# A change to a kernel

A Trainium2 kernel in raw Bass. Each change is traced through the code before it is run; then its result is given, and at the end why.

## The inputs

From the reference program:

~~~python
kernel_name = 'mk_seq_postln_d2_jaxref_r8_7fea7b'
~~~

The reference program's inputs, by name, type and shape:

~~~text
L0_attn_x: float32 [8, 256, 256]
L0_attn_in_proj_w: float32 [768, 256]
L0_attn_in_proj_b: float32 [768]
L0_attn_short_w: float32 [768, 1, 3]
L0_attn_short_b: float32 [768]
L0_attn_mlp_w0: float32 [64, 3]
L0_attn_mlp_b0: float32 [64]
L0_attn_sin_freq: float32 [1, 64]
L0_attn_mlp_w1: float32 [64, 64]
L0_attn_mlp_b1: float32 [64]
L0_attn_mlp_w2: float32 [64, 64]
L0_attn_mlp_b2: float32 [64]
L0_attn_mlp_w3: float32 [256, 64]
L0_attn_filter_bias: float32 [256]
L0_attn_out_proj_w: float32 [256, 256]
L0_attn_out_proj_b: float32 [256]
L0_ffn_W1: float32 [1024, 256]
L0_ffn_W2: float32 [256, 1024]
L0_ffn_W3: float32 [1024, 256]
L1_attn_Wq: float32 [256, 256]
L1_attn_Wk: float32 [256, 64]
L1_attn_Wv: float32 [256, 64]
L1_attn_Wo: float32 [256, 256]
L1_ffn_w_gate: float32 [256, 64]
L1_ffn_w_shared_up: float32 [256, 128]
L1_ffn_w_shared_down: float32 [64, 256]
L1_ffn_w_up: float32 [64, 256, 64]
L1_ffn_w_down: float32 [64, 32, 256]
~~~

## The kernel

This version passes the check below. Parts that the changes do not touch are left out, as marked.

~~~python
from contextlib import ExitStack
import concourse.bass as bass
from concourse import mybir
F32 = mybir.dt.float32
F32R = mybir.dt.float32r
BF16 = mybir.dt.bfloat16
U32 = mybir.dt.uint32
I32 = mybir.dt.int32
ALU = mybir.AluOpType
ACT = mybir.ActivationFunctionType
AX_X = mybir.AxisListType.X
P = 128
NB, L, D = 8, 256, 256
TOK = NB * L
LT = L // P
# ... lines 16 to 23 left out
E, EH, HS = 64, 32, 64
TOPK, CAP = 6, 128
EPT = P // EH
ET = E // EPT
# ... lines 28 to 33 left out
ROUND = 12582912.0
MLP_COLS = (64, 128, 192, 448, 452, 708, 964)
EW = 3 * D + P
NSLOT = E * CAP
CODE, GATE, DEST = D, D + 8, D + 14
RW = D + 20
NOWHERE = 1 << 20
# ... lines 41 to 46 stand in the diff
                 out):
    with ExitStack() as ctx:
        layers_memory = ExitStack()
        def sb(name, shape, dt=F32):
            return layers_memory.enter_context(nc.sbuf_tensor(name, shape, dt))
        def lent(name, shape, dt=F32):
            with nc.sbuf_tensor(name, shape, dt) as buffer:
# ... lines 54 to 58 left out
        xtok = keep_sb("xtok", [P, NB * LT, D])
# ... lines 60 to 63 left out
        scratch = keep_sb("scratch", [P, 1])
# ... lines 65 to 73 left out
        before = keep_sb("before", [P, E], BF16)
# ... lines 75 to 81 left out
        dests_both = keep_sb("dests", [P, 2, LT, TOPK])
# ... lines 83 to 125 left out
        slot_int, own_int, dest_int = x3s[:, 0, 0:E].bitcast(I32), x3s[:, 0, E:2 * E].bitcast(I32), \
            x3s[:, 1, 0:LT * TOPK].bitcast(I32)
# ... lines 128 to 162 left out
        def d_sb(name, shape, dt=F32):
            return keep_sb("mix_" + name, shape, dt)
        wex = d_sb("wex", [P, ET + 1, 3 * D])
        hshared = d_sb("hshared", [HS, TOK])
        gshared = d_sb("gshared", [HS, RTOK])
        vshared = d_sb("vshared", [HS, RTOK])
        gx = d_sb("gx", [P, XBUF, EPT, RW])
        gxT = d_sb("gxT", [P, 2, 2, 2 * D])
        gth = d_sb("gth", [P, 2, CAP])
        gh = d_sb("gh", [P, 2, CAP])
        gy = d_sb("gy", [P, YBUF, EPT, D])
        mine = d_sb("mine", [P, ET, EPT, TOPK])
        both = d_sb("both", [P, ET, EPT, 2, TOPK])
        gate_dest = d_sb("gate_dest", [P, ET, EPT, 2])
        where = d_sb("where", [P, ET, EPT], U32)
# ... lines 178 to 183 stand in the diff
        ps = ctx.enter_context(nc.psum_tensor("ps", [P, 8, 512], F32))
        bank = [ps[:, n, :] for n in range(8)]
        s_mat, s_filt, s_conv, s_u, s_wout, s_x, s_xT, s_w2l, s_wc = (sem("s_" + n) for n in (
            "mat", "filt", "conv", "u", "wout", "x", "xT", "w2l", "wc"))
        s_wb = [sem("s_w1"), sem("s_w3")]
        s_zero, s_sent, s_wex = sem("s_zero"), sem("s_sent"), sem("s_wex")
# ... lines 190 to 192 left out
        s_back = [sem(f"s_back{n}") for n in range(KBUF)]
        s_out = [sem(f"s_out{n}") for n in range(2)]
# ... lines 195 to 201 left out
        i_ids = sem("i_ids")
        i_pads = sem("i_pads")
        i_bout = sem("i_bout")
        names = """a_full a_free a_u a_conv a_vT a_vtok a_Vr a_Yr a_Yi a_yx a_ln a_x1hi a_x1T a_dve a_pool a_var
                   a_rstd a_kept a_Vi b_full b_free b_th b_g b_h b_ln b_x2T b_dve b_pool b_var b_rstd
                   b_kept c_qv c_sq c_ms c_rs c_q c_v c_qt c_qtc c_ktc c_s c_p c_pv c_y c_den c_ssum c_yn c_wo c_ss
# ... lines 208 to 214 stand in the diff
                self.eng, self.s, self.per, self.n = eng, s, per, 0
            def begin(self, b):
                if self.n and self.per is None:
                    self.per = self.n
                self.b, self.n = b, 0
            def link(self, ins):
# ... lines 221 to 224 left out
        def at(eng, name, b, k, per):
            eng.wait_ge(S[name], b * per + k)
        def ago(eng, name, b, k, per):
            if not (isinstance(b, int) and b == 0):
                eng.wait_ge(S[name], (b - 1) * per + k)
        def hold():
            nc.vector.memset(scratch[:, :], 0.0)
        def tiles(b):
            return bass.ds(b * LT, LT)
        def toks(b):
            return bass.ds(b * L, L)
        def halves(t):
            return t.rearrange("p (a n) -> p a n", a=2)
        ORDER = """R.ln1 R.ln2 A.u0 B.up0 C.qv A.u1 R.tr B.up1 A.u2 R.logit B.up2 B.up3 C.q A.vT B.up4
                   B.up5 A.real C.qt A.imag S.send B.up6 C.s0 B.up7 C.s1 A.mix C.p0 C.s2 R.route B.down0 B.down1
                   A.back C.p1 A.out C.s3 C.p2 C.p3 A.ln1 A.ln2 B.down2 C.den B.down3 B.ln1 C.spread
                   B.ln2 A.tr R.pos R.slot C.out0 C.out1 C.square B.tr""".split()
        FIRST = """F.0 A.u0 F.1 F.2 A.u1 F.3 A.u2 A.vT F.4 A.real F.5 F.6 A.imag A.mix A.back A.out A.ln1
                   A.ln2 A.tr F.7""".split()
        LAST_BUT_ONE = """R.ln1 B.up0 C.qv B.up1 B.up2 B.up3 R.ln2 S.send R.tr R.logit C.q B.up4 C.qt B.up5
                          B.up6 C.s0 C.s1 C.p0 C.s2 R.route B.up7 B.down0 B.down1 C.p1 C.s3 C.p2 C.p3
                          C.den B.down2 B.down3 C.spread B.ln1 R.pos R.slot C.out0 C.out1 B.ln2 C.square
                          B.tr""".split()
        LAST = """R.ln1 C.qv R.ln2 R.tr R.logit R.route R.pos C.q S.send H.0 C.qt C.s0 C.s1 C.p0 C.s2 H.1 C.p1 R.slot
                  T.send C.s3 C.p2 C.p3 C.den C.spread H.2 C.out0 C.out1 C.square""".split()
        LAST_ROUTING = "R.ln1 R.ln2 R.tr R.logit R.route R.pos R.slot T.send H.3".split()
        def layers(eng, steps, after_first=None):
# ... lines 252 to 262 left out
            with eng.Fori(4, NB) as i:
                turn(i, i - 1, i - 2, i - 3, i - 4)
            turn(None, NB - 1, NB - 2, NB - 3, NB - 4, LAST_BUT_ONE)
            turn(None, None, NB - 1, NB - 2, NB - 3, LAST)
            turn(None, None, None, NB - 1, None, LAST_ROUTING)
        def sent_before(eng, b):
            if not (isinstance(b, int) and b == 0):
                eng.wait_ge(s_sent, b * 16 * LT * TOPK)
        def first_two_through(eng):
            at(eng, "a_kept", NB - 1, 1, 1)
            at(eng, "b_kept", NB - 1, 1, 1)
            at(eng, "b_x2T", NB - 1, 1, 1)
# ... lines 275 to 278 left out
        def _(sp):
            sp.dma_start(mlp_sb, mlp).then_inc(s_filt, 16)
            sp.dma_start(decay_sb[:, :, :], decay).then_inc(s_filt, 16)
            sp.dma_start(ident_sb[:, :], ident_in).then_inc(s_mat, 16)
            sp.dma_start(mats_sb[:, :, :], mats).then_inc(s_mat, 16)
            sp.dma_start(w2_sb[:, :, :], w2).then_inc(s_w2l, 16)
            sp.dma_start(bout[:, :], b_out).then_inc(s_x, 16)
            sp.dma_start(xtok[:, :, :], x).then_inc(s_x, 16)
            for q, src in enumerate((w1, w3)):
                sp.dma_start(w13raw[:, q, :, :], src).then_inc(s_wb[q], 16)
            for dst, src in ((wqv_sb[:, :, :], wqv), (wg_sb[:, :, :], wgate)):
                sp.dma_start(dst, src).then_inc(s_wc, 16)
            heads = wo.rearrange("(m a s) g d -> a s m g d", m=2, a=2)
            for g in range(2):
                for i in range(4):
                    n = (4 * g + i) * DH
                    sp.dma_start(wo_sb[n:n + DH, :, :], heads[i // 2, 0:DH, :, i % 2 * 2 + g, :]).then_inc(s_wc, 16)
            sp.wait_ge(i_zero, 1)
            zero = send[:, LT - 1, :]
            sp.dma_start(xdisp.rearrange("(p r) w -> p r w", p=P),
                         zero.unsqueeze(1).broadcast_to([P, NSLOT // P, RW])).then_inc(s_zero, 16)
            sp.dma_start(routed.rearrange("(p r) w -> p r w", p=P),
                         zero[:, 0:D].unsqueeze(1).broadcast_to([P, TOK * TOPK // P, D])).then_inc(s_zero, 16)
            first_two_through(sp)
            sp.dma_start(wex[:, ET, :], wexp[ET, :, 0:3 * D]).then_inc(s_wexs, 16)
            sp.dma_start(wex[:, 0:ET, :], wexp[0:ET, :, 0:3 * D].rearrange("j p w -> p j w")).then_inc(s_wex, 16)
            sp.wait_ge(s_sent, NB * 16 * LT * TOPK)
            for j in range(GROUPS):
                if j >= XBUF:
                    sp.wait_ge(s_gy[(j - XBUF) % YBUF], 16 * EPT * ((j - XBUF) // YBUF + 1))
                rows = xdisp[j * EPT * CAP:(j + 1) * EPT * CAP, :].rearrange("(e p) w -> p e w", p=P)
                sp.dma_start(gx[:, j % XBUF, :, :], rows).then_inc(s_gx[j % XBUF], 16)
            for n in range(YBUF):
# ... lines 312 to 319 stand in the diff
                sp.wait_ge(s_out[n], 16 * (NB // 2))
        @block.scalar
        def _(act):
            act.dma_start(conv_sb[:, :], conv).then_inc(s_conv, 16)
            act.dma_start(xT0[:, :, 0:L], xT[:, :, 0:L]).then_inc(s_u, 16)
            act.dma_start(win[:, :, :], w_in).then_inc(s_u, 16)
            act.dma_start(wout[:, :, :], w_out).then_inc(s_wout, 16)
# ... lines 327 to 334 left out
            def a_u(b, part):
                at(act, "a_full", b, part + 1, 9)
                ago(act, "a_yx" if part == 2 else "a_vT", b, 1, 1)
                for q in range(2):
                    m = 4 - 2 * part + q
                    nc.scalar.activation(u[:, m, 2:L + 2], halves(bank[0])[:, q, :], ACT.Identity,
                                         bias=bin_sb[:, m:m + 1])
                    last = nc.scalar.activation(uc[:, m, :], halves(bank[0])[:, q, :], ACT.Identity,
                                                bias=bias2[:, m:m + 1], scale=sw[:, 2, m:m + 1])
                last.then_inc(S["a_u"], 1)
            def a_vtok(b):
                at(act, "a_full", b, 4, 9)
                nc.scalar.activation(vtok[:, :, :], halves(bank[0]), ACT.Copy).then_inc(S["a_vtok"], 1)
            def a_spec(b, k):
                at(act, "a_full", b, 5 + k, 9)
                ago(act, "a_Yr", b, 1, 1)
                ago(act, "a_Yi", b, 1, 1)
                nc.scalar.activation((Vr, Vi)[k][:, :, :], halves(bank[0]), ACT.Copy)\
                    .then_inc(S[("a_Vr", "a_Vi")[k]], 1)
            def a_x1T(b):
                at(act, "a_full", b, 9, 9)
                ago(act, "b_full", b, 8, 10)
                nc.scalar.activation(x1hi[:, :, :], halves(bank[0]), ACT.Copy).then_inc(S["a_x1hi"], 1)
            def b_th(b, h):
# ... lines 359 to 361 left out
                else:
                    ago(act, "b_g", b, h + 7, 8)
                nc.scalar.activation(th[:, h % 2, :], bank[1 + h % 2][:, 0:L], ACT.Tanh, scale=0.5)\
                    .then_inc(S["b_th"], 1)
            def b_x2T(b):
                at(act, "b_full", b, 10, 10)
                ago(act, "c_qv", b, 1, 1)
                nc.scalar.activation(x2T[:, :, :], halves(bank[2]), ACT.Copy).then_inc(S["b_x2T"], 1)
# ... lines 370 to 398 left out
            def c_ss(b):
                at(act, "c_wo", b, 1, 1)
                at(act, "c_ms", b, 1, 1)
                for t in range(LT):
                    last = nc.scalar.activation(sq[:, t, 0:D], halves(bank[5])[:, t, :], ACT.Square,
                                                scale=D ** -0.5)
                last.then_inc(S["c_ss"], 1)
            def c_ynT(b):
                at(act, "c_back", b, 1, 1)
                nc.scalar.activation(ynT[:, :, :], halves(bank[6]), ACT.Copy).then_inc(S["c_ynT"], 1)
            def c_x3(b):
                at(act, "c_tr", b, 1, 1)
                nc.scalar.activation(x3s[:, :, :], halves(bank[5]), ACT.Copy).then_inc(S["c_x3"], 1)
# ... lines 412 to 418 left out
            def c_sc(b):
                at(act, "c_lg", b, 1, 1)
                ago(act, "c_pick", b, 1, 1)
                nc.scalar.activation(rep[:, :, :], bank[5][:, 0:LT * E].rearrange("p (t e) -> p t e", t=LT),
                                     ACT.Tanh, scale=0.5).then_inc(S["c_sc"], 1)
            def h_act(r):
# ... lines 425 to 427 left out
                ago(act, "h_h", r, 1, 1)
                nc.scalar.activation(gshared[:, :], bank[r % 2][0:HS, :], ACT.Tanh, scale=0.5).then_inc(S["h_th"], 1)
                nc.scalar.activation(vshared[:, :], bank[r % 2][HS:2 * HS, :], ACT.Copy).then_inc(S["h_v"], 1)
# ... lines 431 to 445 left out
            def g_tanh(j):
# ... lines 447 to 449 left out
                nc.scalar.activation(gth[:, j % 2, :], bank[j % 2][:, 0:CAP], ACT.Tanh, scale=0.5)\
                    .then_inc(S["g_th"], 1)
            def g_rows(j):
# ... lines 453 to 456 left out
                for i in (0, 1):
                    last = nc.scalar.activation(gy[:, j % YBUF, i, :], bank[4 + i][:, 0:D], ACT.Copy,
                                                scale=gate_dest[:, j, i, 0:1])
                last.then_inc(S["g_ya"], 1)
            g_half(0)
            for j in range(GROUPS):
                if j + 1 < GROUPS:
                    g_half(j + 1)
                g_tanh(j)
                if j:
# ... lines 467 to 472 stand in the diff
        def _(pe):
            mm, tr = nc.tensor.matmul, nc.tensor.transpose
            ident = ident_sb[:, :]
            def f_pe(k):
                if k == 0:
                    pe.wait_ge(s_filt, 32)
                    mm(bank[3][0:FO, 0:L], m0, pos_sb, start=True, stop=True).then_inc(i_pe, 1)
                elif k < 3:
                    pe.wait_ge(i_act, k)
                    mm(bank[3][0:FO, 0:L], (m1, m2)[k - 1], hf, start=True, stop=True).then_inc(i_pe, 1)
                elif k == 3:
                    pe.wait_ge(i_act, 3)
                    for t in range(LT):
                        last = mm(halves(bank[3])[:, t, :], hf[:, t * P:(t + 1) * P], m3, start=True, stop=True)
                    last.then_inc(i_pe, 1)
                else:
                    pe.wait_ge(i_dve, 20)
                    pe.wait_ge(s_mat, 32)
                    for q, (first, wide) in enumerate((("cos_t", "cos_w"), ("msin_t", "msin_w"))):
                        view = halves(bank[1 + q])
                        mm(view[:, 0, :], mat[first], taps[:, 0, :], start=True, stop=True)
                        mm(view[:, 1, :], mat[first], taps[:, 1, :], start=True, stop=False)
                        last = mm(view[:, 1, :], mat[wide], taps[:, 0, :], start=False, stop=True)
                    last.then_inc(i_pe, 1)
            def hadamard():
                pe.wait_ge(i_w2, 6)
                for q in range(HT // 2):
                    mm(bank[4 + q][:, :], mat["had"], w2_tmp[:, 2 * q:2 * q + 2, :].rearrange("p a d -> p (a d)"),
# ... lines 501 to 504 left out
            def a_u(b, part):
# ... lines 506 to 508 left out
                for q in range(2):
                    m = 4 - 2 * part + q
                    for c in range(DT):
                        last = mm(halves(bank[0])[:, q, :], win[:, c, m * P:(m + 1) * P], xT0[:, c, toks(b)],
                                  start=c == 0, stop=c == DT - 1)
                last.then_inc(S["a_full"], 1)
            def a_wait(b, k):
                name, n, per = (("a_x1T", 1, 1), ("a_u", 1, 3), ("a_u", 2, 3), ("a_u", 3, 3), ("a_vtok", 1, 1),
                                ("a_Vr", 1, 1), ("a_Vi", 1, 1), ("a_yx", 1, 1), ("a_free", 1, 1))[k]
                (ago if k == 0 else at)(pe, name, b, n, per)
# ... lines 519 to 677 left out
            def c_pos(b):
# ... lines 679 to 687 left out
                mm(bank[7][:, E:2 * E], onesb[:, :], before[:, :], start=False, stop=True).then_inc(S["c_pos"], 1)
            def h_pe(r):
# ... lines 690 to 695 left out
                for c in range(DT):
                    last = mm(bank[r % 2][:, :], wex[:, ET, c * P:(c + 1) * P], x3T[:, c, r * RTOK:(r + 1) * RTOK],
                              start=c == 0, stop=c == DT - 1)
                last.then_inc(S["h_up"], 1)
            steps = {**{f"F.{k}": lambda _, k=k: f_pe(k) for k in range(5)}, "A.u0": lambda b: a_u(b, 0),
                     "A.u1": lambda b: a_u(b, 1), "A.u2": lambda b: a_u(b, 2), "A.vT": a_vT,
                     "A.real": lambda b: a_dft(b, 0), "A.imag": lambda b: a_dft(b, 1), "A.back": a_idft,
# ... lines 703 to 711 left out
            def g_turn(j):
                pe.wait_ge(s_gx[j % XBUF], 16 * (j // XBUF + 1))
                for h, freed in enumerate(("g_xa", "g_xb")):
                    if j:
                        pe.wait_ge(S[freed], j)
                    for i in (0, 1):
                        for c in range(DT):
                            last = tr(bank[2 + h][:, (i * DT + c) * P:(i * DT + c + 1) * P],
                                      gx[:, j % XBUF, 2 * h + i, c * P:(c + 1) * P], ident)
                    last.then_inc(S["g_tr"], 1)
            def g_up(j):
# ... lines 723 to 729 left out
                for q in range(2):
                    for c in range(DT):
                        for i in range(EPT):
                            cols = slice(q * D + c * P + i * EH, q * D + c * P + (i + 1) * EH)
                            n = (i % 2 * DT + c) * CAP
                            last = mm(bank[j % 2][i * EH:(i + 1) * EH, q * CAP:(q + 1) * CAP], wex[:, j, cols],
                                      gxT[:, j % 2, i // 2, n:n + CAP], start=c == 0, stop=c == DT - 1,
                                      skip_group_check=True)
                last.then_inc(S["g_up"], 1)
            def g_down(j):
                pe.wait_ge(S["g_h"], j + 1)
# ... lines 741 to 746 stand in the diff
                last.then_inc(S["g_dn"], 1)
            g_turn(0)
            for j in range(GROUPS):
                if j + 1 < GROUPS:
                    g_turn(j + 1)
                g_up(j)
                if j:
                    g_down(j - 1)
# ... lines 755 to 770 stand in the diff
            setup = Chain(dve, i_dve)
            setup.begin(0)
            dve.wait_ge(s_conv, 16)
            V.memset(u[:, :, 0:2], 0.0).then_inc(i_bias2, 1)
            V.tensor_tensor(bias2[:, :], bin_sb, sw[:, 2, :], ALU.mult).then_inc(i_bias2, 1)
            dve.wait_ge(i_bias2, 2)
            V.tensor_tensor(bias2[:, :], bias2[:, :], sbias, ALU.add).then_inc(i_bias2, 1)
            dve.wait_ge(s_filt, 32)
            def f_argument(k):
                dve.wait_ge(i_pe, k + 1)
                setup.link(V.tensor_scalar(arg, bank[3][0:FO, 0:L], mb[:, k:k + 1], mb[:, 3:4], ALU.add, ALU.mult))
                setup.settle()
                setup.link(V.tensor_scalar(turns, arg, 1.0 / TWO_PI, ROUND, ALU.mult, ALU.add))
                setup.settle()
                setup.link(V.tensor_scalar(turns, turns, ROUND, None, ALU.subtract))
                setup.settle()
                for part in (TWO_PI_HI, TWO_PI_LO):
                    setup.link(V.scalar_tensor_tensor(out=arg, in0=turns, scalar=-part, in1=arg,
                                                      op0=ALU.mult, op1=ALU.add))
                    setup.settle()
                setup.link(V.tensor_scalar(arg, arg, PI_SAFE, -PI_SAFE, ALU.min, ALU.max))
            def f_taps():
                dve.wait_ge(i_pe, 4)
                setup.link(V.tensor_tensor(taps[:, :, :], halves(bank[3]), decay_sb[:, :, :], ALU.mult))
                setup.settle()
                setup.link(V.tensor_tensor(taps[0:1, 0, :], taps[0:1, 0, :], fb, ALU.add))
            def f_spectra():
                dve.wait_ge(i_pe, 5)
                setup.link(V.tensor_copy(Kr[:, :, :], halves(bank[1])))
                setup.link(V.tensor_copy(Ki[:, :, :], halves(bank[2])))
# ... lines 801 to 803 left out
            def w13_rest(q):
                dve.wait_ge(i_w13hi, q + 1)
                V.tensor_tensor(w13lo[:, q, :, :], w13raw[:, q, :, :], w13hi[:, q, :, :].bitcast(F32), ALU.subtract)\
                    .then_inc(i_w13, 1)
            def w2_back():
                for q in range(HT // 2):
                    dve.wait_ge(i_w2pe, q + 1)
                    last = V.tensor_copy(w2_sb[:, 2 * q:2 * q + 2, :], halves(bank[4 + q]))
                last.then_inc(i_w2done, 1)
            chains = {k: Chain(dve, S[k.lower() + "_dve"]) for k in "ABCR"}
            def stats(key, b, rows):
                ch, k = chains[key], key.lower()
                for t in range(LT):
                    ch.link(V.bn_stats(stat[key][:, t, :], rows[:, t, :]))
# ... lines 818 to 822 left out
            def norm(key, b, rows, normed):
                k = key.lower()
                at(dve, k + "_rstd", b, 1, 1)
                for t in range(LT):
                    V.tensor_scalar(normed[:, t, :], rows[:, t, :], mv[key][:, t, 0:1], rstd[key][:, t:t + 1],
                                    ALU.subtract, ALU.mult).then_inc(S[k + "_ln"], 1)
            def a_conv(b, part):
# ... lines 830 to 845 left out
                if part == 1:
                    ch.settle()
                    at(dve, "a_conv", b, 2, 3)
                    V.tensor_tensor(vT[:, :, :], uc[:, 4:6, :], uc[:, 2:4, :], ALU.mult).then_inc(S["a_vT"], 1)
# ... lines 850 to 862 left out
            def a_Yr(b):
# ... lines 864 to 866 left out
                spectrum(b, Yr, Vr, Vi, ALU.subtract).then_inc(S["a_Yr"], 1)
            def a_Yi(b):
                at(dve, "a_Yr", b, 1, 1)
                spectrum(b, Yi, Vi, Vr, ALU.add).then_inc(S["a_Yi"], 1)
            def a_yx(b):
                at(dve, "a_full", b, 7, 9)
                at(dve, "a_conv", b, 3, 3)
                V.tensor_tensor(yx[:, :, :], halves(bank[0]), uc[:, 0:2, :], ALU.mult).then_inc(S["a_yx"], 1)
            def a_ln(b):
# ... lines 876 to 878 left out
                V.tensor_tensor(lnA_in[:, :, :], halves(bank[0]), xtok[:, tiles(b), :],
                                ALU.add).then_inc(S["a_free"], 1)
# ... lines 881 to 890 left out
            def b_h(b, h):
# ... lines 892 to 897 left out
                V.scalar_tensor_tensor(out=hT[:, h, :], in0=th[:, h % 2, :], scalar=1.0, in1=o[:, 0, :],
                                       op0=ALU.add, op1=ALU.mult).then_inc(S["b_g"], 1)
                at(dve, "b_g", b, h + 1, 8)
                V.tensor_tensor(hT[:, h, :], hT[:, h, :], o[:, 1, :], ALU.mult).then_inc(S["b_h"], 1)
# ... lines 902 to 921 left out
            def c_split(b):
# ... lines 923 to 925 left out
                for t in range(LT):
# ... lines 927 to 939 left out
                    V.tensor_tensor(qpad[:, t, :, 2:4, :], q.unsqueeze(2).broadcast_to([P, HQ, 2, DH]),
                                    qpad[:, t, :, 0:2, :].bitcast(F32), ALU.subtract).then_inc(S["c_q"], 1)
# ... lines 942 to 948 left out
            def c_y(b, p):
# ... lines 950 to 952 left out
                V.tensor_copy(yT[:, 2 * p:2 * p + 2, :], halves(bank[7])).then_inc(S["c_y"], 1)
            def c_rden(b):
# ... lines 955 to 959 left out
                for t in range(LT):
                    V.tensor_tensor(ytok[:, t, :].rearrange("p (n d) -> p n d", d=DH), heads[:, t, :, 0:DH],
                                    rden[:, t, :, :].rearrange("p g h -> p (g h)").unsqueeze(2)
                                    .broadcast_to([P, HQ, DH]), ALU.mult).then_inc(S["c_yn"], 1)
            def c_ln(b):
                at(dve, "c_ss", b, 1, 1)
                ago(dve, "c_rms", b, 1, 1)
                V.tensor_reduce(ssq[:, :], sq[:, :, 0:D], AX_X, ALU.add).then_inc(S["c_ssum"], 1)
# ... lines 968 to 1011 left out
            def c_slots(b):
# ... lines 1013 to 1022 left out
                V.tensor_tensor(key[:, :, :], key[:, :, :], kept[:, :, :], ALU.mult).then_inc(S["c_key"], 1)
# ... lines 1024 to 1049 left out
            def h_dve(r):
# ... lines 1051 to 1054 left out
                h = hshared[:, r * RTOK:(r + 1) * RTOK]
                V.scalar_tensor_tensor(out=gshared[:, :], in0=gshared[:, :], scalar=1.0, in1=bank[r % 2][0:HS, :],
                                       op0=ALU.add, op1=ALU.mult).then_inc(S["h_g"], 1)
                at(dve, "h_g", r, 1, 1)
                V.scalar_tensor_tensor(out=h, in0=gshared[:, :], scalar=0.5, in1=vshared[:, :],
                                       op0=ALU.mult, op1=ALU.mult).then_inc(S["h_h"], 1)
            steps = {**f_steps, "A.u0": lambda b: a_conv(b, 0), "A.u1": lambda b: a_conv(b, 1),
                     "A.u2": lambda b: a_conv(b, 2), "A.imag": a_Yr, "A.mix": a_Yi, "A.back": a_yx, "A.ln1": a_ln, "A.ln2": a_ln2,
# ... lines 1063 to 1074 left out
            def g_meta(j):
                dve.wait_ge(s_gx[j % XBUF], 16 * (j // XBUF + 1))
                row = gx[:, j % XBUF, :, :]
                V.tensor_tensor(mine[:, j, :, :], row[:, :, CODE:CODE + TOPK], own[:, j * EPT:(j + 1) * EPT].unsqueeze(2)
                                .broadcast_to([P, EPT, TOPK]), ALU.is_equal).then_inc(S["g_mt"], 1)
                dve.wait_ge(S["g_mt"], 4 * j + 1)
                V.tensor_tensor(both[:, j, :, :, :], row[:, :, GATE:RW].rearrange("p e (q k) -> p e q k", q=2),
                                mine[:, j, :, :].unsqueeze(2).broadcast_to([P, EPT, 2, TOPK]), ALU.mult)\
                    .then_inc(S["g_mt"], 1)
                dve.wait_ge(S["g_mt"], 4 * j + 2)
                V.tensor_reduce(gate_dest[:, j, :, :], both[:, j, :, :, :], AX_X, ALU.add).then_inc(S["g_mt"], 1)
                dve.wait_ge(S["g_mt"], 4 * j + 3)
                V.tensor_scalar(where[:, j, :], gate_dest[:, j, :, 1], float(NOWHERE), None, ALU.add)\
                    .then_inc(S["g_mt"], 1)
            def g_hidden(j):
# ... lines 1090 to 1093 left out
                V.scalar_tensor_tensor(out=h, in0=gth[:, j % 2, :], scalar=1.0, in1=bank[j % 2][:, 0:CAP],
                                       op0=ALU.add, op1=ALU.mult).then_inc(S["g_g"], 1)
                dve.wait_ge(S["g_g"], j + 1)
                V.tensor_tensor(h, h, bank[j % 2][:, CAP:2 * CAP], ALU.mult).then_inc(S["g_h"], 1)
            def g_rows(j):
                dve.wait_ge(S["g_dn"], j + 1)
                if j >= YBUF:
                    dve.wait_ge(s_gy[j % YBUF], 16 * EPT * (j // YBUF))
                for i in (2, 3):
# ... lines 1103 to 1108 stand in the diff
                if j + 1 < GROUPS:
                    g_half(j + 1)
                    g_meta(j + 1)
                g_hidden(j)
                if j:
                    g_rows(j - 1)
            g_rows(GROUPS - 1)
# ... lines 1116 to 1131 stand in the diff
                at(dve, "e_st", b, 1, 1)
                hold()
# ... lines 1134 to 1151 stand in the diff
            Gp.memset(onesb[:, :], 1.0)
            Gp.memset(before[:, :], 0.0)
            Gp.memset(mhalf[:, :], -0.5)
            Gp.memset(rms_eps[:, :], RMS_EPS)
            Gp.memset(ln_eps[:, :], LN_EPS)
            Gp.memset(send[:, LT - 1, :], 0.0).then_inc(i_zero, 1)
            Gp.memset(dests_step[:, :, :], float(L * TOPK))
            Gp.iota(slot_int[:, :], pattern=[[-CAP, E]], base=NSLOT, channel_multiplier=0)
            Gp.iota(own_int[:, :], pattern=[[-CAP, E]], base=NSLOT, channel_multiplier=-1)
            Gp.iota(dest_int[:, :], pattern=[[P * TOPK, LT], [1, TOPK]], base=-L * TOPK - NOWHERE,
                    channel_multiplier=TOPK).then_inc(i_ids, 1)
            pool.wait_ge(i_ids, 1)
            Gp.tensor_copy(slot_base[:, :], slot_int[:, :])
            Gp.tensor_copy(own[:, :], own_int[:, :])
            Gp.tensor_copy(dests[:, :, :].rearrange("p t k -> p (t k)"), dest_int[:, :]).then_inc(i_ids, 1)
            Gp.memset(kpad[:, :, :, :, :].bitcast(F32), 0.0)
            Gp.memset(vaug[:, :, :, :], 0.0).then_inc(i_pool, 1)
            pool.wait_ge(i_pool, 1)
            Gp.memset(vaug[:, :, :, DH:DH + 1], 1.0)
            pool.wait_ge(s_mat, 32)
            Gp.tensor_copy(identr[:, :], ident_sb[:, :])
            Gp.tensor_copy(trib[:, :], mat["tri"]).then_inc(i_pads, 1)
            def with_bias(some):
                pool.wait_ge(s_x, 32)
                for t in some:
                    last = Gp.tensor_tensor(out=xtok[:, t, :], in0=xtok[:, t, :], in1=bout[:, :], op=ALU.add)
                last.then_inc(i_bout, 1)
            def w2_across():
                pool.wait_ge(s_w2l, 16)
                src, dst = w2_sb, w2_tmp
                for n, step in enumerate((1, 2, 4)):
                    s = src[:, :, :].rearrange("p (o two i) d -> p o two i d", two=2, i=step)
                    d = dst[:, :, :].rearrange("p (o two i) d -> p o two i d", two=2, i=step)
                    for o in range(HT // (2 * step)):
                        Gp.tensor_tensor(out=d[:, o, 0], in0=s[:, o, 0], in1=s[:, o, 1], op=ALU.add)
                        last = Gp.tensor_tensor(out=d[:, o, 1], in0=s[:, o, 0], in1=s[:, o, 1], op=ALU.subtract)
# ... lines 1188 to 1191 left out
            def rstd_of(key, b):
                k = key.lower()
                at(pool, k + "_var", b, 1, 1)
                ago(pool, k + "_ln", b, 2, 2)
                Gp.tensor_tensor(out=rstd[key][:, :], in0=mv[key][:, :, 1], in1=ln_eps[:, :], op=ALU.add)\
                    .then_inc(S[k + "_pool"], 1)
                at(pool, k + "_pool", b, 1, 1)
                Gp.tensor_tensor(out=rstd[key][:, :], in0=rstd[key][:, :], in1=mhalf[:, 0:LT], op=ALU.pow)\
                    .then_inc(S[k + "_rstd"], 1)
            def keep(key, b, src):
                k = key.lower()
                at(pool, k + "_ln", b, 2, 2)
                Gp.tensor_copy(xtok[:, tiles(b), :], src[:, :, :]).then_inc(S[k + "_kept"], 1)
# ... lines 1205 to 1208 left out
            def c_rs(b):
                at(pool, "c_ms", b, 1, 1)
                ago(pool, "c_q", b, 2, 2)
                for t in range(LT):
                    last = Gp.tensor_tensor(out=rs[:, t, :], in0=ms[:, t, :], in1=rms_eps[:, :], op=ALU.add)
                last.then_inc(S["c_pool"], 1)
                at(pool, "c_pool", b, 1, 2)
                for t in range(LT):
                    Gp.tensor_tensor(out=rs[:, t, :], in0=rs[:, t, :], in1=mhalf[:, :], op=ALU.pow)\
                        .then_inc(S["c_rs"], 1)
            def c_rows(b):
                at(pool, "c_ssum", b, 1, 1)
                ago(pool, "c_wod", b, 1, 1)
                Gp.tensor_tensor(out=rms[:, :], in0=ssq[:, :], in1=rms_eps[:, 0:LT], op=ALU.add)\
                    .then_inc(S["c_pool"], 1)
                at(pool, "c_pool", b, 2, 2)
                Gp.tensor_tensor(out=rms[:, :], in0=rms[:, :], in1=mhalf[:, 0:LT], op=ALU.pow).then_inc(S["c_rms"], 1)
            def r_rows(b):
                keep("R", b, lnC)
            def c_before(b):
                at(pool, "c_pos", b, 1, 1)
                Gp.tensor_tensor(out=before[:, :], in0=before[:, :], in1=picked[:, 0, :], op=ALU.add)\
                    .then_inc(S["c_cnt"], 1)
                at(pool, "c_cnt", b, 1, 1)
                Gp.tensor_tensor(out=before[:, :], in0=before[:, :], in1=picked[:, 1, :], op=ALU.add)\
                    .then_inc(S["c_before"], 1)
            def r_send(b):
                at(pool, "c_slot", b, 1, 1)
                at(pool, "c_copy", b, 1, 1)
                ago(pool, "c_ids", b, 2, 2)
                goes = send[:, :, DEST:DEST + TOPK]
                Gp.tensor_tensor(out=goes, in0=dests[:, :, :], in1=dests_step[:, :, :], op=ALU.add)\
                    .then_inc(S["c_ids"], 1)
                at(pool, "c_ids", b, 1, 2)
                Gp.tensor_tensor(out=dests[:, :, :], in0=dests[:, :, :], in1=dests_step[:, :, :], op=ALU.add)\
                    .then_inc(S["c_ids"], 1)
                for t in range(LT):
                    for k in range(TOPK):
                        Gp.indirect_dma_start(
# ... lines 1248 to 1255 left out
            layers(pool, steps, lambda: with_bias(range(LT, NB * LT)))
            for j in range(GROUPS):
                pool.wait_ge(S["g_ya"], j + 1)
                pool.wait_ge(S["g_yb"], j + 1)
                pool.wait_ge(S["g_mt"], 4 * j + 4)
                for i in range(EPT):
                    Gp.indirect_dma_start(
                        out=routed, out_offset=bass.IndirectOffsetOnAxis(ap=where[:, j, i:i + 1], axis=0),
                        in_=gy[:, j % YBUF, i, :], in_offset=None, bounds_check=TOK * TOPK - 1, oob_is_err=False)\
# ... lines 1265 to 1280 stand in the diff
                Gp.tensor_tensor(out=rstdE[:, b % 2, :], in0=rstdE[:, b % 2, :], in1=mhalf[:, 0:LT], op=ALU.pow)\
                    .then_inc(S["e_rstd"], 1)
            for b in range(NB):
                e_half(b)
                if b:
                    e_power(b - 1)
            e_power(NB - 1)
def kernel(**inputs):
# ... lines 1289 to 1294 left out
    def rows(a):
# ... lines 1296 to 1301 left out
    wexp = np.zeros((ET + 1, P, EW), up.dtype)
    for q, part in enumerate((up[:, :, :EH], up[:, :, EH:])):
        a = part.reshape(ET, EPT, DT, P, EH).transpose(0, 3, 2, 1, 4)
        wexp[:ET, :, q * D:(q + 1) * D] = a.reshape(ET, P, D)
    wexp[:ET, :, 2 * D:3 * D] = v["L1_ffn_w_down"].reshape(ET, P, D)
    wexp[:ET, :, 3 * D:] = n[None, :, None] % E == EPT * np.arange(ET)[:, None, None] + n[None, None, :] // EH
    shared = v["L1_ffn_w_shared_up"].reshape(DT, P, 2, HS)
    for c in range(DT):
        for q in range(2):
            wexp[ET, :, c * P + q * HS:c * P + (q + 1) * HS] = shared[c, :, 1 - q]
    wexp[ET, :HS, 2 * D:3 * D] = v["L1_ffn_w_shared_down"]
    x = v["L0_attn_x"].reshape(TOK, D)
    laid = {
        "x": rows(x), "xT": rows(x.T),
        "w_in": rows(v["L0_attn_in_proj_w"].T),
# ... lines 1317 to 1319 left out
        "w_out": rows(v["L0_attn_out_proj_w"].T), "b_out": np.broadcast_to(v["L0_attn_out_proj_b"], (P, D)),
        "w1": rows(v["L0_ffn_W1"].T), "w3": rows(v["L0_ffn_W3"].T), "w2": rows(v["L0_ffn_W2"].T),
        "wqv": rows(np.concatenate([v["L1_attn_Wq"], v["L1_attn_Wv"]], axis=1)),
        "wo": wo_pad.reshape(P, G, D), "wgate": rows(v["L1_ffn_w_gate"]),
# ... lines 1324 to 1367 left out
~~~

## The check

Each version is built for the chip and then run in the instruction-level simulator with its race detector on. The run must end, and the outputs must be finite and agree with the reference within bounds. A version can fail by a data race, a semaphore race, a deadlock, NaN or inf, wrong values, a read of memory that it has not written, or a refusal by the build. The simulator fills memory that was never written with NaN and refuses most reads of bytes that still belong to an earlier tile. The race detector takes semaphore waits and drains, with what follows from them, as order. Queue order serves between TensorE's matmuls and transposes, except in the row-tile case below; on another engine it does not order a compute instruction's write after an earlier compute instruction's read, whatever the distance. It also counts as data races, when nothing orders them, two engines on one PSUM bank and 32-partition quadrant, reads included; two matmuls from different row tiles of one tiling mode into one bank and quadrant; and two Pool instructions in which different Q7 cores both read or both write the same 16 partitions, the cores being counted from each operand's start partition. A wait on an engine's compute instruction covers its earlier compute instructions. Most reads of SBUF or PSUM bytes last written under another tensor's name are refused, padding included.

## Change 1, to the kernel above

~~~diff
--- before.py
+++ after.py
@@ -41,6 +41,8 @@
 ROUNDS = 4
 RTOK = TOK // ROUNDS
 GROUPS = ET
+PE_ROWS = 3
+VECTOR_ROWS = (0, 1)
 XBUF, YBUF, KBUF = 6, 3, 4
 MATS = ["cos_t", "msin_t", "cos_w", "msin_w", "icos", "imsin", "sumsel", "tri", "had"]
 def mixed_kernel(nc, x, xT, w_in, conv, mlp, w_out, b_out, w1, w3, w2, wqv, wo, wgate, ident_in, mats, decay, wexp,
@@ -178,6 +180,7 @@
         back = wex[:, 0:ET, :].rearrange("p (n t a) w -> p n t (a w)", n=KBUF, t=LT)
         half = d_sb("half", [P, 2, LT, D])
         lnE, lnE_in = d_sb("lnE", [P, 2, LT, D]), d_sb("lnE_in", [P, 2, LT, D])
+        nmrE = d_sb("nmrE", [P, 2, LT])
         statE, mvE, rstdE = d_sb("statE", [P, 2, LT, 6]), d_sb("mvE", [P, 2, LT, 2]), d_sb("rstdE", [P, 2, LT])
         xdisp = nc.dram_tensor("xdisp", (NSLOT, RW), F32, kind="Internal").ap()
         routed = nc.dram_tensor("routed", (TOK * TOPK, D), F32, kind="Internal").ap()
@@ -208,7 +211,7 @@
                    c_rms c_wod c_tr c_x3 c_dve c_pool r_pool r_var r_rstd r_kept r_ln c_lg c_sc c_pick c_pos c_key
                    c_slot c_copy c_ids c_before c_cnt r_dve c_rden c_back c_ynT
                    g_mt h_up h_th h_v h_g h_h g_tr g_xa g_xb g_up g_th g_g g_h g_dn g_ya g_yb
-                   e_pe e_half e_p e_sum e_acc e_st e_var e_pow e_rstd e_ln""".split()
+                   e_x e_pe e_half e_p e_a e_b e_sum e_nmr e_st e_var e_pow e_rstd e_ln""".split()
         S = {n: sem(n) for n in names}
         class Chain:
             def __init__(self, eng, s, per=None):
@@ -312,8 +315,9 @@
                 sp.wait_ge(s_gy[n], 16 * EPT * len(range(n, GROUPS, YBUF)))
             for b in range(NB):
                 if b >= KBUF:
-                    at(sp, "e_pe", b - KBUF, LT, LT)
+                    at(sp, "e_pe", b - KBUF, 1, 1)
                     at(sp, "e_half", b - KBUF, 1, 1)
+                    at(sp, "e_a", b - KBUF, 1, 1)
                 rows = routed[b * L * TOPK:(b + 1) * L * TOPK, :].rearrange("(t p k) d -> p t (k d)", p=P, k=TOPK)
                 sp.dma_start(back[:, b % KBUF, :, :], rows).then_inc(s_back[b % KBUF], 16)
             for n in range(2):
@@ -467,6 +471,13 @@
                     g_rows(j - 1)
             g_rows(GROUPS - 1)
             for b in range(NB):
+                at(act, "e_nmr", b, 1, 1)
+                if b >= 2:
+                    act.wait_ge(s_out[b % 2], 16 * (b // 2))
+                for t in range(LT):
+                    nc.scalar.activation(lnE[:, b % 2, t, :], lnE_in[:, b % 2, t, :], ACT.Identity,
+                                         bias=nmrE[:, b % 2, t:t + 1], scale=rstdE[:, b % 2, t:t + 1])\
+                        .then_inc(S["e_ln"], 1)
                 at(act, "e_ln", b, LT, LT)
                 act.dma_start(out[:, b * LT:(b + 1) * LT, :], lnE[:, b % 2, :, :]).then_inc(s_out[b % 2], 16)
         @block.tensor
@@ -741,6 +752,9 @@
                 if j:
                     pe.wait_ge(S["g_ya"], j)
                     pe.wait_ge(S["g_yb"], j)
+                    pe.wait_ge(S["e_x"], j)
+                mm(bank[6][:, D:2 * D], hshared[:, j * P:(j + 1) * P], wex[0:HS, ET, 2 * D:3 * D],
+                   start=True, stop=True)
                 for i in range(EPT):
                     k = slice(i * EH, (i + 1) * EH)
                     last = mm(bank[4 + i][:, 0:D], gh[k, j % 2, :], wex[k, j, 2 * D:3 * D], start=True, stop=True)
@@ -755,16 +769,12 @@
             g_down(GROUPS - 1)
             for b in range(NB):
                 pe.wait_ge(s_back[b % KBUF], 16 * (b // KBUF + 1))
-                for t in range(LT):
-                    n = b * LT + t
-                    if n >= 4:
-                        pe.wait_ge(S["e_sum"], n - 3)
-                    sums = bank[n % 4][:, 0:D]
-                    mm(sums, hshared[:, n * P:(n + 1) * P], wex[0:HS, ET, 2 * D:3 * D], start=True, stop=False)
-                    for k in range(TOPK // 2):
-                        last = mm(sums, ident, back[:, b % KBUF, t, k * D:(k + 1) * D], start=False,
-                                  stop=k == TOPK // 2 - 1)
-                    last.then_inc(S["e_pe"], 1)
+                if b >= 4:
+                    pe.wait_ge(S["e_sum"], b - 3)
+                for k in range(PE_ROWS):
+                    last = mm(bank[b % 4][:, :], ident, back[:, b % KBUF, :, k * D:(k + 1) * D],
+                              start=k == 0, stop=k == PE_ROWS - 1)
+                last.then_inc(S["e_pe"], 1)
         @block.vector
         def _(dve):
             V = nc.vector
@@ -1103,6 +1113,7 @@
                     last = V.tensor_scalar(gy[:, j % YBUF, i, :], bank[4 + i][:, 0:D],
                                            gate_dest[:, j, i, 0:1], None, ALU.mult)
                 last.then_inc(S["g_yb"], 1)
+                V.tensor_tensor(xtok[:, j, :], bank[6][:, D:2 * D], xtok[:, j, :], ALU.add).then_inc(S["e_x"], 1)
             g_half(0)
             g_meta(0)
             for j in range(GROUPS):
@@ -1116,16 +1127,29 @@
             def e_sum(b):
                 if b >= 2:
                     at(dve, "e_ln", b - 2, LT, LT)
-                for t in range(LT):
-                    n = b * LT + t
-                    dve.wait_ge(S["e_pe"], n + 1)
-                    V.tensor_tensor(lnE_in[:, b % 2, t, :], bank[n % 4][:, 0:D], xtok[:, n, :], ALU.add)\
-                        .then_inc(S["e_sum"], 1)
-                dve.wait_ge(S["e_sum"], (b + 1) * LT)
-                at(dve, "e_half", b, 1, 1)
-                V.tensor_tensor(lnE_in[:, b % 2, :, :], lnE_in[:, b % 2, :, :], half[:, b % 2, :, :], ALU.add)\
-                    .then_inc(S["e_acc"], 1)
-                at(dve, "e_acc", b, 1, 1)
+                else:
+                    dve.wait_ge(S["e_x"], GROUPS)
+                total = lnE_in[:, b % 2, :, :]
+                more = VECTOR_ROWS[b % 2]
+                if more:
+                    dve.wait_ge(s_back[b % KBUF], 16 * (b // KBUF + 1))
+                    V.tensor_tensor(total, back[:, b % KBUF, :, (TOPK - 1) * D:TOPK * D], xtok[:, tiles(b), :], ALU.add)\
+                        .then_inc(S["e_a"], 1)
+                    at(dve, "e_a", b, 1, 1)
+                    at(dve, "e_half", b, 1, 1)
+                    V.tensor_tensor(total, half[:, b % 2, :, :], total, ALU.add).then_inc(S["e_b"], 1)
+                else:
+                    at(dve, "e_half", b, 1, 1)
+                    V.tensor_tensor(total, half[:, b % 2, :, :], xtok[:, tiles(b), :], ALU.add)\
+                        .then_inc(S["e_b"], 1)
+                    at(dve, "e_b", b, 1, 1)
+                    V.memset(scratch[:, :], 0.0).then_inc(S["e_a"], 1)
+                if b:
+                    e_nmr(b - 1)
+                at(dve, "e_b", b, 1, 1)
+                at(dve, "e_pe", b, 1, 1)
+                V.tensor_tensor(total, halves(bank[b % 4]), total, ALU.add).then_inc(S["e_sum"], 1)
+                at(dve, "e_sum", b, 1, 1)
                 for t in range(LT):
                     last = V.bn_stats(statE[:, b % 2, t, :], lnE_in[:, b % 2, t, :])
                 last.then_inc(S["e_st"], 1)
@@ -1134,18 +1158,13 @@
                 for t in range(LT):
                     last = V.bn_aggr(mvE[:, b % 2, t, :], statE[:, b % 2, t, :])
                 last.then_inc(S["e_var"], 1)
-            def e_norm(b):
+            def e_nmr(b):
                 at(dve, "e_rstd", b, 1, 1)
-                if b >= 2:
-                    dve.wait_ge(s_out[b % 2], 16 * (b // 2))
-                for t in range(LT):
-                    V.tensor_scalar(lnE[:, b % 2, t, :], lnE_in[:, b % 2, t, :], mvE[:, b % 2, t, 0:1],
-                                    rstdE[:, b % 2, t:t + 1], ALU.subtract, ALU.mult).then_inc(S["e_ln"], 1)
+                V.scalar_tensor_tensor(out=nmrE[:, b % 2, :], in0=mvE[:, b % 2, :, 0], scalar=-1.0,
+                                       in1=rstdE[:, b % 2, :], op0=ALU.mult, op1=ALU.mult).then_inc(S["e_nmr"], 1)
             for b in range(NB):
                 e_sum(b)
-                if b:
-                    e_norm(b - 1)
-            e_norm(NB - 1)
+            e_nmr(NB - 1)
         @block.gpsimd
         def _(pool):
             Gp = nc.gpsimd
@@ -1265,16 +1284,20 @@
                         .then_inc(s_gy[j % YBUF], 16)
             def e_half(b):
                 pool.wait_ge(s_back[b % KBUF], 16 * (b // KBUF + 1))
-                ago(pool, "e_acc", b, 0, 1)
-                k = TOPK // 2
-                rows = [back[:, b % KBUF, :, n * D:(n + 1) * D] for n in range(k, TOPK)]
-                Gp.tensor_tensor(out=half[:, b % 2, :, :], in0=rows[0], in1=rows[1], op=ALU.add)\
-                    .then_inc(S["e_p"], 1)
-                at(pool, "e_p", b, 1, 1)
-                Gp.tensor_tensor(out=half[:, b % 2, :, :], in0=half[:, b % 2, :, :], in1=rows[2], op=ALU.add)\
-                    .then_inc(S["e_half"], 1)
+                if b >= 2:
+                    at(pool, "e_b", b - 2, 1, 1)
+                rows = [back[:, b % KBUF, :, n * D:(n + 1) * D] for n in range(PE_ROWS, TOPK - VECTOR_ROWS[b % 2])]
+                total = half[:, b % 2, :, :]
+                if len(rows) == 2:
+                    Gp.tensor_tensor(out=total, in0=rows[0], in1=rows[1], op=ALU.add).then_inc(S["e_half"], 1)
+                else:
+                    Gp.tensor_tensor(out=total, in0=rows[0], in1=rows[1], op=ALU.add).then_inc(S["e_p"], 1)
+                    pool.wait_ge(S["e_p"], b // 2 + 1)
+                    Gp.tensor_tensor(out=total, in0=total, in1=rows[2], op=ALU.add).then_inc(S["e_half"], 1)
             def e_power(b):
                 at(pool, "e_var", b, 1, 1)
+                if b >= 2:
+                    at(pool, "e_ln", b - 2, LT, LT)
                 Gp.tensor_tensor(out=rstdE[:, b % 2, :], in0=mvE[:, b % 2, :, 1], in1=ln_eps[:, :], op=ALU.add)\
                     .then_inc(S["e_pow"], 1)
                 at(pool, "e_pow", b, 1, 1)
~~~

### Trace

1. The hunks, in order.
 - New constants: PE_ROWS = 3, VECTOR_ROWS = (0, 1).
 - New tile nmrE [P, 2, LT].
 - Semaphores: e_x, e_a, e_b, e_nmr are added and e_acc is dropped.
 - sp: the reload of `back` waits e_pe at one per batch, e_half, and e_a.
 - ACT: the final normalisation moves here, into lnE.
 - PE `g_down`: a new matmul into bank 6, columns 256:512, with a wait on e_x.
 - PE tail: three 512-column matmuls per batch into bank b%4.
 - DVE `g_rows`: xtok[:, j] += bank 6. `e_sum` is rewritten and `e_nmr` replaces `e_norm`.
 - Pool: `e_half` sums 3 or 2 rows, and `e_power` gains a wait.

2. Sizes. EPT = 4, ET = GROUPS = 16, LT = 2, and NB*LT = 16. The new `hshared[:, j * P:(j + 1) * P]` with j = 15 ends at 2048 = TOK, and xtok[:, 15] exists, so each token tile is covered once. nmrE adds 16 bytes per partition. Three net semaphores are added.

3. Are hshared and the shared weights ready at `g_down(0)`? PE waits g_h >= 1, set by DVE's `g_hidden(0)`, which is queued after every `h_dve`. A wait on an engine's compute instruction covers its earlier compute instructions, so the h_h writes are in. wex[:, ET] is loaded whole by one DMA, and `h_pe` already reads that slot; its wait is among the lines left out. `back` aliases only wex[:, 0:ET], so the tail loads do not touch it.

4. Bank 6 now carries two groups. The shared matmul has K = 64 at rows 0-63 into columns 256:512. The i = 2 matmul has K = 32 at rows 64-95 into columns 0:256. Both are single start/stop matmuls, so the second start clears only written-bits. The Trainium skill's page on PSUM says `first_mm` clears bits and not data, so columns 256:512 survive.
 Is this a row-tile race? The rule concerns row tiles of one tiling mode; a 64-row tile and a 32-row tile belong to different modes. The removed tail put a 64-row and then a 128-row matmul into one bank, another mix of modes. Not a counted race.

5. Bank 6 against DVE. `g_rows(j)` waits g_dn >= j+1, reads columns 0:256 (i = 2), then columns 256:512 for e_x. `g_down(j)` waits `e_x` >= j. For j = 1 this is e_x(0); for j = 15 it is fifteen increments. ACT's `g_rows` reads only banks 4 and 5. At j = 0 the earlier users of bank 6 are closed through g_h, whose `g_hidden` needs ACT's tanh. On PE the wait for e_x(j-1) precedes `g_down(j)`, and DVE's `g_rows(j-1)` needs only g_dn j, so no cycle.

6. DVE now writes xtok during the expert phase. The last Pool writer is `r_rows(7)` (r_kept). Pool's `r_send(7)` waits c_ids, set by its own later instruction, before its scatters. sp waits for all s_sent before loading gx, and DVE's `g_meta(0)` waits s_gx. LAST_ROUTING places R.ln2 before T.send, but the table mapping steps to Pool functions is left out. The printed chain orders the write. Later reads: `e_sum(0)` waits e_x >= 16, so all sixteen tiles are complete, and this covers later batches on the same engine.

7. PE tail. b = 0: s_back[0] >= 16, then three matmuls into bank 0, moving operand back[:, 0, :, kD:(k+1)D] = 2 x 256 = 512 columns, start at k = 0. That is exactly one bank. The output is written flat as [128, 512] while the moving operand is [128, 2, 256]; element counts agree, and the Trainium skill does not say that the dims must match. b = 4 waits e_sum >= 1, batch 0's read of bank 0. b = 7 waits e_sum >= 4, bank 3's read. The first use of banks 0-3 follows s_back, which follows every s_gy and so every expert read of those banks.

8. Row accounting. Even b: PE 0-2, Pool 3, 4, 5, DVE none. Odd b: PE 0-2, Pool 3-4, DVE column (TOPK-1)*D, row 5. All six are summed, plus xtok holding residual and shared output. e_p counts only even batches: b = 0 waits 1, b = 2 waits 2, b = 6 waits 4; `b // 2 + 1` matches.

9. `half` and `back` reuse. `e_half(b)` waits e_b >= b-1, the DVE read of half[b%2] in batch b-2. sp at b = 4 waits e_pe >= 1, e_half >= 1, e_a >= 1; at b = 5 each is >= 2, where e_a(1) is the real DVE read of row 5. In even batches the memset of scratch supplies the count, so e_a stays one per batch, from one engine in order. s_back[1] cannot pass 16 before its readers are finished, so no wait is ambiguous.

10. DVE order, b = 1: e_x wait, s_back[1], e_a, e_half, e_b, then `e_nmr(0)`, then e_pe and e_sum. Each rewrite of `total` waits for the previous one. b = 2: e_ln >= 2 first, ACT's batch 0; that needs `e_nmr(0)`, issued in `e_sum(1)`. Could `e_nmr(b-1)` block? It needs e_rstd(b-1) from Pool, issued after `e_half(b)`, which needs only s_back, e_b(b-2) and, in even batches, Pool's own e_p. `e_power(b-1)` additionally needs e_ln(b-3), whose e_nmr was issued in `e_sum(b-2)`. At the end, `e_nmr(7)` needs e_ln(5) through `e_power(7)`, already reachable. No cycle.

11. Small tiles, each with parity b%2.
 - rstdE(b) is rewritten after e_ln(b-2), which follows both ACT's read and DVE's `e_nmr` read.
 - mvE(b) is rewritten by bn_aggr after e_ln(b-2), covering the same-engine read in `e_nmr(b-2)` and Pool's read.
 - nmrE(b) is rewritten after `e_sum(b)` waited e_ln(b-2).
 - statE(b): bn_aggr(b-2) is confirmed by e_var through e_rstd.
 - lnE_in(b): the same e_ln wait closes it.

12. ACT computes Identity(x * rstd + nmr), nmr = -mean * rstd, both [P, 1] fp32 pointers, which ACTIVATE takes. ACT's e_nmr wait carries e_sum and e_rstd. lnE reuse: b = 2 waits s_out[0] >= 16, b = 7 waits s_out[1] >= 48; three stores have gone by then. The store waits e_ln >= 2(b+1), sixteen at the end.

13. Weighing: no step leaves an open fault. The riskiest new access is the shared matmul into bank 6 beside the expert output, closed by `pe.wait_ge(S["e_x"], j)` and by the differing tiling modes. What remains is the unmatched dims of the 512-column matmul and the lines left out. The forecast is a pass.

Verdict before the run: it passes the check (chance of passing: 86 in 100).

### Result

The version passed the check.

## Why change 1 passed

A near version failed with a data race:

~~~text
PsumBankConflict: PSUM bank conflict (core 0): Activation READ(ps) and the earlier PE WRITE(ps) both use PSUM bank 4, partitions 0-31, and nothing orders them: the earlier instruction is PE instruction #1964 and engine Activation is only synchronized with PE instructions through #1963.
Prior Instruction I-2760 :  PE Matmult out=[dt.float32@ps_set+2304:[[4096, 128], [1, 256]]] in=[dt.float32@mix_wex_set+12800:[[13056, 64], [1, 256]], dt.float32@mix_hshared_set:[[2048, 64], [1, 128]]] start_tensor_calc=True stop_tensor_calc=True tile_size=(64, 128) tile_position=(0, 0)  update:S[e_sh]++1
[cut]
~~~

From that version to this one (the hunks that bear on the fault; one other is left out):

~~~diff
--- before.py
+++ after.py
@@ -753,13 +753,11 @@
                     pe.wait_ge(S["g_ya"], j)
                     pe.wait_ge(S["g_yb"], j)
+                    pe.wait_ge(S["e_x"], j)
+                mm(bank[6][:, D:2 * D], hshared[:, j * P:(j + 1) * P], wex[0:HS, ET, 2 * D:3 * D],
+                   start=True, stop=True)
                 for i in range(EPT):
                     k = slice(i * EH, (i + 1) * EH)
                     last = mm(bank[4 + i][:, 0:D], gh[k, j % 2, :], wex[k, j, 2 * D:3 * D], start=True, stop=True)
                 last.then_inc(S["g_dn"], 1)
-            def e_shared(n):
-                if n >= 2:
-                    pe.wait_ge(S["e_x"], n - 1)
-                mm(bank[4 + n % 2][:, D:2 * D], hshared[:, n * P:(n + 1) * P], wex[0:HS, ET, 2 * D:3 * D],
-                   start=True, stop=True).then_inc(S["e_sh"], 1)
             g_turn(0)
             for j in range(GROUPS):
@@ -769,7 +767,5 @@
                 if j:
                     g_down(j - 1)
-                    e_shared(j - 1)
             g_down(GROUPS - 1)
-            e_shared(NB * LT - 1)
             for b in range(NB):
                 pe.wait_ge(s_back[b % KBUF], 16 * (b // KBUF + 1))
@@ -1118,8 +1114,5 @@
                                            gate_dest[:, j, i, 0:1], None, ALU.mult)
                 last.then_inc(S["g_yb"], 1)
-            def e_shared(n):
-                dve.wait_ge(S["e_sh"], n + 1)
-                V.tensor_tensor(xtok[:, n, :], bank[4 + n % 2][:, D:2 * D], xtok[:, n, :], ALU.add)\
-                    .then_inc(S["e_x"], 1)
+                V.tensor_tensor(xtok[:, j, :], bank[6][:, D:2 * D], xtok[:, j, :], ALU.add).then_inc(S["e_x"], 1)
             g_half(0)
             g_meta(0)
@@ -1131,12 +1124,10 @@
                 if j:
                     g_rows(j - 1)
-                    e_shared(j - 1)
             g_rows(GROUPS - 1)
-            e_shared(NB * LT - 1)
             def e_sum(b):
                 if b >= 2:
                     at(dve, "e_ln", b - 2, LT, LT)
                 else:
-                    dve.wait_ge(S["e_x"], NB * LT)
+                    dve.wait_ge(S["e_x"], GROUPS)
                 total = lnE_in[:, b % 2, :, :]
                 more = VECTOR_ROWS[b % 2]
~~~

The riskiest addition is the shared-expert matmul into a PSUM bank that the expert rows also use. This version writes `bank[6][:, D:2 * D]` before the four expert matmuls. The only engine that reads bank 6 in this phase is Vector: `g_rows` takes `for i in (2, 3)` and then the `xtok` add. The next write waits `pe.wait_ge(S["e_x"], j)`, and Vector's reads wait `dve.wait_ge(S["g_dn"], j + 1)`, which covers the earlier shared matmul.

The near version wrote `bank[4 + n % 2][:, D:2 * D]` after `g_down(j - 1)`. ScalarE reads banks 4 and 5 with `for i in (0, 1)` and is released by g_dn, while the shared matmul, issued after that increment, raised only e_sh, on which Vector waited. The message says exactly this: Activation READ against PE WRITE on bank 4, partitions 0-31, Activation synchronized only through #1963 and the write being #1964, with `update:S[e_sh]++1`. Disjoint columns do not help. The rule, in the check and the Trainium skill's PSUM page, is by bank and 32-partition quadrant. Bank 6 has no ScalarE reader here, and e_x orders the one reader it has.

The trace in hindsight. Step 5 decided it: Vector alone reads bank 6, `e_x` guards the rewrite, and ScalarE's `g_rows` stays on banks 4 and 5. Step 13's other ground, "the differing tiling modes", keeps PE against PE apart, while the near failure was PE against Activation. Step 5 slips once: it says `g_rows(j-1)` "needs only g_dn j", but from the fourth group on `g_rows` also waits s_gy. Pool raises that from the scatters of an earlier group, so its conclusion of no cycle stands. Step 3 partly and step 6 rested on left-out lines (the waits in `h_pe`, the step table for Pool); the pass settles those for the simulator, as it does step 7's doubt about the flat 512-column output and step 4's mixed 64- and 32-row matmuls in one bank. What the chip does with two different tiling modes in one bank was not run.

To carry over. When a matmul is added to a PSUM bank already in use, list every engine that reads any columns of that bank and quadrant, and check that each one's wait covers the new write and that the new write waits for each one's read.
